# A change to a kernel

A Trainium2 kernel in Tile. Each change is traced through the code before it is run; then its result is given, and at the end why.

## The inputs

From the reference program:

~~~python
kernel_name = 'mk_macaron_d2_jaxref_r8_5292e3'
~~~

The reference program's inputs, by name, type and shape:

~~~text
L0_attn_x: float32 [2, 512, 512]
L0_attn_norm_w: float32 [512]
L0_attn_in_proj_w: float32 [18560, 512]
L0_attn_conv_w: float32 [10240, 4]
L0_attn_conv_b: float32 [10240]
L0_attn_dt_bias: float32 [128]
L0_attn_A_log: float32 [128]
L0_attn_Dp: float32 [128]
L0_attn_gnorm_w: float32 [8192]
L0_attn_out_proj_w: float32 [512, 8192]
L0_ffn_w1: int32 [5504, 64]
L0_ffn_s1: float32 [11008]
L0_ffn_w2: int32 [5504, 64]
L0_ffn_s2: float32 [11008]
L0_ffn_w3: int32 [5504, 64]
L0_ffn_s3: float32 [11008]
L1_attn_Wq: float32 [512, 512]
L1_attn_Wk: float32 [128, 512]
L1_attn_Wv: float32 [128, 512]
L1_attn_Wo: float32 [512, 512]
L1_ffn_Wq: float32 [64, 512]
L1_ffn_Wr: float32 [48, 64]
L1_ffn_aux_keys: float32 [128, 64]
L1_ffn_aux_values: float32 [128, 512]
L1_ffn_Wvd: float32 [32, 512]
L1_ffn_Wvu: float32 [512, 32]
L1_ffn_Wu1: float32 [128, 512]
L1_ffn_bu1: float32 [128]
L1_ffn_Wu2: float32 [1, 128]
L1_ffn_bu2: float32 [1]
L1_ffn_gate_w1: float32 []
L1_ffn_gate_bias: float32 []
L1_ffn_log_rel: float32 [128]
~~~

## The kernel

This version passes the check below. Parts that the changes do not touch are left out, as marked.

~~~python
from contextlib import ExitStack, contextmanager
import numpy as np
import concourse.bacc as bacc
import concourse.bass as bass
import concourse.tile as tile
from concourse import mybir
from concourse.bass_utils import run_bass_kernel_spmd as run_spmd
F32 = mybir.dt.float32
BF16 = mybir.dt.bfloat16
F32R = mybir.dt.float32r
I32 = mybir.dt.int32
AF = mybir.ActivationFunctionType
ALU = mybir.AluOpType
AX = mybir.AxisListType
P = 128
NB, S, D = 2, 512, 512
NT = NB * S // P
NC = S // P
KD = D // P
# ... lines 20 to 22 left out
NH, HP, NG = 128, 64, 8
# ... lines 24 to 26 left out
AH, AKV, HD = 32, 8, 16
BOT, RDIM, NSLOT, VB = 64, 48, 128, 32
BIG = 1e30
# ... lines 30 to 38 left out
class Kernel:
    def __init__(self, tc, ctx, a, out):
# ... lines 41 to 43 left out
        self.xpool = ctx.enter_context(tc.tile_pool(name="xpool", bufs=1))
        self.dram = ctx.enter_context(
            tc.tile_pool(name="scratch", bufs=1, space=bass.MemoryType.DRAM)
# ... lines 47 to 49 left out
        self.ident = masks[:, 0, :]
        self.upper = masks[:, 1, :]
        self.below = masks[:, 2, :]
# ... lines 53 to 63 left out
    def ssm_const(self):
        with self.tc.tile_pool(name="ssm_const", bufs=1) as pool:
            self.sc = pool
            self.small = pool.tile([P, 80 * 5 + 2 * NPT + KD], F32, name="small")
            self.later = pool.tile([P, S], F32, name="later")
# ... lines 69 to 71 left out
    def weights(self, name, w, w2):
        with (
            self.tc.tile_pool(name=f"w_{name}", bufs=w) as self.wpool,
            self.tc.tile_pool(name=f"w2_{name}", bufs=w2) as self.w2pool,
# ... lines 76 to 78 left out
    def banks(self, name, **tags):
        with ExitStack() as ctx:
            self.psum = {
                tag: ctx.enter_context(
                    self.tc.tile_pool(name=f"{name}_{tag}", bufs=n, space=bass.MemoryType.PSUM)
# ... lines 84 to 87 left out
    def ps(self, tag, shape, name):
        if tag not in self.psum:
            tag = "s"
        return self.psum[tag].tile(shape, F32, tag=tag, name=name)
# ... lines 92 to 99 left out
    def norm_parts(self, tag, each=None, gain=None):
        nc, pool = self.nc, self.npool
        mv = pool.tile([P, NT, 2], F32, tag="mv", name=f"mv_{tag}", bufs=2)
        rstd = pool.tile([P, NT], F32, tag="rstd", name=f"rstd_{tag}", bufs=2)
        hT = [
            self.xpool.tile([P, KD, S], F32, tag=f"hT{b}", name=f"hT{b}_{tag}")
            for b in range(NB)
        ]
        done = {}
        def start(t):
            st = pool.tile([P, 6], F32, tag="bnst", name=f"bnst_{tag}{t}", bufs=3)
            nc.vector.bn_stats(out=st, in_=self.x[t])
            nc.vector.bn_aggr(out=mv[:, t, :], in_=st)
            r = rstd[:, t : t + 1]
            nc.scalar.activation(r, mv[:, t, 1:2], AF.Sqrt, bias=self.eps[:, 0:1])
            nc.vector.reciprocal(r, r)
            h = pool.tile([P, D], F32, tag="h", name=f"h_{tag}{t}", bufs=3)
            nc.vector.tensor_scalar(
                out=h, in0=self.x[t], scalar1=mv[:, t, 0:1], scalar2=r,
                op0=ALU.subtract, op1=ALU.mult,
            )
            done[t] = h if each is None else each(t, h)
        def turn(t):
            h = done.pop(t)
            pt = self.ps("tr", [P, KD, P], f"hps_{tag}{t}")
            for k in range(KD):
                nc.tensor.transpose(pt[:, k, :], h[:, k * P : (k + 1) * P], self.ident)
            c = t % NC
            dst = hT[t // NC][:, :, c * P : (c + 1) * P]
            if gain is None:
                nc.scalar.copy(dst, pt)
            else:
                nc.vector.tensor_tensor(
                    out=dst, in0=pt, in1=gain.unsqueeze(2).to_broadcast([P, KD, P]), op=ALU.mult
                )
        return hT, start, turn
    def norm(self, tag, each=None, gain=None):
        hT, start, turn = self.norm_parts(tag, each, gain)
        for t in range(NT):
            start(t)
            turn(t)
        return hT
# ... lines 142 to 155 left out
    def unpack_in(self, pool, which, ht):
# ... lines 157 to 161 left out
        for half in range(2):
            rows = slice(half * 64, half * 64 + 64)
            nc.sync.dma_start(out=wi[rows], in_=q)
            nc.sync.dma_start(out=sc[rows], in_=s[half].partition_broadcast(64))
        wt = self.wpool.tile([P, KD, P], F32, tag="w", name=f"w{which}_{ht}")
        for half in range(2):
            rows = slice(half * 64, half * 64 + 64)
# ... lines 169 to 171 left out
    def unpack_out(self, pool, ht):
# ... lines 173 to 176 left out
        for qd in range(4):
            rows = slice(qd * 32, qd * 32 + 32)
# ... lines 179 to 185 left out
        wt = self.w2pool.tile([P, D], F32, tag="w2", name=f"w2_{ht}")
        nc.vector.tensor_tensor(out=wt, in0=wi, in1=sc, op=ALU.mult)
        return wt
    def ffn(self, n, then=None):
        tc, nc = self.tc, self.nc
        first = n == 0
# ... lines 192 to 208 left out
        with tc.tile_pool(name=f"ffn{n}", bufs=2) as pool:
            hT = self.norm(f"f{n}")
# ... lines 211 to 231 left out
            with self.in_order():
                parts = then() if then is not None else None
                for t in range(NT):
                    b, c = divmod(t, NC)
                    po = self.ps("mm", [P, D], f"fo{n}_{t}")
                    for ht in range(NHT):
                        nc.tensor.matmul(
                            po, lhsT=act[ht][:, b, c * P : (c + 1) * P], rhs=w2[ht],
# ... lines 240 to 245 left out
                    if parts is not None:
                        hT, start, turn = parts
# ... lines 248 to 254 left out
    def ssm(self, hT, start, turn):
        tc, nc = self.tc, self.nc
        self.hT, self.turn = hT, turn
        with ExitStack() as ctx:
            self.sp = ctx.enter_context(tc.tile_pool(name="ssm", bufs=1))
# ... lines 260 to 266 left out
            for n in range(len(self.steps) + 2):
                self.period(n)
    def ssm_norm(self):
        nc, small, a = self.nc, self.small, self.a
        nc.sync.dma_start(out=small, in_=a["ssm_small"])
        nc.sync.dma_start(out=self.later, in_=a["later"])
# ... lines 273 to 280 left out
        def each(t, h):
            nc.gpsimd.tensor_tensor(out=self.x[t], in0=self.x[t], in1=h, op=ALU.add)
            sq = self.sc.tile([P, D], F32, tag="sqn", name=f"sqn{t}", bufs=2)
            m = ms[:, t : t + 1]
            nc.scalar.activation(sq, h, AF.Square, accum_out=m)
            nc.scalar.activation(m, m, AF.Sqrt, bias=self.eps[:, 0:1], scale=1.0 / D)
# ... lines 287 to 289 left out
        return self.norm_parts("s", each, small[:, 400 + 2 * NPT :])
    def dt_z(self, b):
        nc, (z, e, o) = self.nc, self.zeo
        bs = slice(b * NC, (b + 1) * NC)
        pz = self.ps("mm" if b else "y", [P, NC, NH], f"pz{b}")
        for c in range(NC):
            for k in range(KD):
                nc.tensor.matmul(
                    pz[:, c, :], lhsT=self.hT[b][:, k, c * P : (c + 1) * P],
                    rhs=self.wdt[:, k, :], start=k == 0, stop=k == KD - 1,
                )
        nc.vector.tensor_tensor(
            out=z[:, bs, :], in0=pz, in1=self.bias[:, 0:1, :].to_broadcast([P, NC, NH]), op=ALU.add
        )
        nc.scalar.activation(e[:, bs, :], z[:, bs, :], AF.Abs)
        nc.scalar.activation(e[:, bs, :], e[:, bs, :], AF.Exp, scale=-1.0)
        nc.vector.tensor_scalar(
            out=o[:, bs, :], in0=e[:, bs, :], scalar1=1.0, scalar2=None, op0=ALU.add
        )
    def dt_log(self, b):
        nc = self.nc
        bs = slice(b * NC, (b + 1) * NC)
        z, e, o = (v[:, bs, :] for v in self.zeo)
        nc.scalar.activation(self.dt[:, bs, :], o, AF.Ln)
    def dt_over(self, b):
        nc = self.nc
        bs = slice(b * NC, (b + 1) * NC)
        z, e, o = (v[:, bs, :] for v in self.zeo)
        nc.vector.scalar_tensor_tensor(
            out=e, in0=o, scalar=-1.0, in1=e, op0=ALU.add, op1=ALU.subtract
        )
        nc.vector.reciprocal(o, o)
    def dt_rest(self, b):
        nc = self.nc
        bs = slice(b * NC, (b + 1) * NC)
# ... lines 325 to 327 left out
        nc.vector.tensor_tensor(out=dt, in0=dt, in1=e, op=ALU.subtract)
        nc.vector.scalar_tensor_tensor(
            out=dt, in0=z, scalar=0.0, in1=dt, op0=ALU.max, op1=ALU.add
# ... lines 331 to 335 left out
    def decay(self, b, name, tag):
        nc = self.nc
        bs = slice(b * NC, (b + 1) * NC)
        m = {"start": self.upper, "dt_end": self.below, "whole": self.ones}[name]
        pd = self.ps(tag, [P, NC, NH], f"pd_{name}{b}")
        nc.tensor.matmul(pd, lhsT=m, rhs=self.zeo[1][:, bs, :], start=True, stop=True)
        d = self.dec[name][:, bs, :]
        nc.scalar.activation(d, pd, AF.Exp)
        if name == "dt_end":
            nc.vector.tensor_tensor(out=d, in0=d, in1=self.dt[:, bs, :], op=ALU.mult)
    def row(self, b, i, tag):
        nc = self.nc
        z, e, o = self.zeo
        v, to = (z, e) if i else (e, o)
        pt = self.ps(tag, [P, NC, P], f"rt{i}_{b}")
        for c in range(NC):
            nc.tensor.transpose(pt[:, c, :], v[:, b * NC + c, :], self.ident)
        to = to[:, b * NC : (b + 1) * NC, :].rearrange("p c t -> p (c t)")
        nc.vector.tensor_copy(to, pt.rearrange("p c t -> p (c t)"))
        nc.sync.dma_start(out=self.rows[b][:, i, :], in_=to)
    def ssm_setup(self):
        nc, sp = self.nc, self.sp
        self.rows = [
            self.dram.tile([NH, 2, S], F32, name=f"rows{b}", tag=f"rows{b}") for b in range(NB)
# ... lines 360 to 366 left out
        nc.scalar.activation(self.bias[:, 1, :], self.bias[:, 1, :], AF.Exp)
        self.dt_z(0)
        self.turn(NT - 1)
        self.dt_z(1)
        for b in range(NB):
# ... lines 372 to 374 left out
        self.group_b(0, 0, late, "po")
        self.group_c(0, 0, late, "po")
# ... lines 377 to 380 left out
        self.decay(0, "start", "po")
        self.row(0, 0, "tr")
        self.decay(0, "whole", "po")
# ... lines 384 to 400 left out
    def project(self, wt, b, name, tag="mm"):
        p = self.ps(tag, [P, S], name)
        for k in range(KD):
            self.nc.tensor.matmul(
                p, lhsT=wt[:, k, :], rhs=self.hT[b][:, k, :], start=k == 0, stop=k == KD - 1
            )
        return p
    def first_tap(self, p, ct, name):
        w = self.convw[:, ct, :]
        acc = self.sp.tile([P, S], F32, tag="acc", name=f"acc_{name}", bufs=2)
        self.nc.scalar.activation(acc, p, AF.Identity, bias=w[:, 4:5], scale=w[:, 3:4])
        return p, w, acc, name
    def conv_taps(self, p, w, acc, name):
        for s in range(1, 4):
            self.nc.vector.scalar_tensor_tensor(
                out=acc[:, s:], in0=p[:, : S - s], scalar=w[:, 3 - s : 4 - s],
                in1=acc[:, s:], op0=ALU.mult, op1=ALU.add,
# ... lines 418 to 421 left out
    def silu(self, out, th, acc):
        self.nc.vector.scalar_tensor_tensor(
            out=out, in0=th, scalar=1.0, in1=acc, op0=ALU.add, op1=ALU.mult
# ... lines 425 to 429 left out
    def group_conv(self, g, b, late, tag, name, ot, ct, bufs):
        sh = self.sh.setdefault((g, b), {})
# ... lines 432 to 434 left out
        def first():
# ... lines 436 to 441 left out
        late.append((first, taps, end))
# ... lines 443 to 446 left out
    def group_bt(self, g, b):
        nc, sh = self.nc, self.sh[g, b]
        pt = self.ps("tr", [P, NC, P], f"bt{g}_{b}")
        for c in range(NC - 1):
            nc.tensor.transpose(pt[:, c, :], sh["BT"][:, c * P : (c + 1) * P], self.ident)
        sh["Btok"] = self.sp.tile([P, NC - 1, P], F32, tag="Btok", name=f"Btok{g}_{b}", bufs=2)
        nc.scalar.copy(sh["Btok"], pt[:, : NC - 1, :])
    def group_cb(self, g, b):
        nc, sh = self.nc, self.sh[g, b]
        pc = self.ps("tr", [P, NC, P], f"cb{g}_{b}")
        for c in range(NC):
            cs = slice(c * P, (c + 1) * P)
# ... lines 459 to 466 left out
    def within(self, cur):
        rows = self.sp.tile([P, 2, 2, S], F32, tag="rows", name=f"rows{cur.n}", bufs=2)
        self.nc.sync.dma_start(
            out=rows, in_=self.rows[cur.b][cur.h0 : cur.h0 + 2].partition_broadcast(P)
        )
        cur.M = []
        for i in range(2):
            m = self.sp.tile([P, S], F32, tag="M", name=f"M{cur.n}_{i}", bufs=4)
            self.nc.vector.tensor_tensor_scan(
                out=m, data0=rows[:, i, 0, :], data1=self.later, initial=0.0,
                op0=ALU.add, op1=ALU.mult,
            )
            cur.M.append(m)
        self.nc.scalar.activation(cur.M[0], cur.M[0], AF.Exp)
        cur.rows = rows
    def times_c(self, cur):
# ... lines 483 to 487 left out
        self.nc.gpsimd.tensor_tensor(
            out=cur.Cs, in0=sh["CT"][:, P:].unsqueeze(1).to_broadcast([P, 2, S - P]),
            in1=cur.rows[:, :, 1, P:], op=ALU.mult,
        )
    def period(self, n):
        nc, sp, a = self.nc, self.sp, self.a
        at = lambda i: self.steps[i] if 0 <= i < len(self.steps) else None
        cur, p1, p2 = at(n), at(n - 1), at(n - 2)
        late = []
        if p1 is not None:
# ... lines 498 to 500 left out
            nc.scalar.activation(v, p1.pg, AF.Tanh, scale=0.5)
            hc = sp.tile([P, NC, P], F32, tag="hc", name=f"hc{p1.n}", bufs=1)
            dt = self.dt[:, b * NC : b * NC + NC, h0 : h0 + 2]
            nc.vector.tensor_tensor(
                out=hc.rearrange(split, h=2), in0=p1.pt.rearrange(split, h=2),
# ... lines 506 to 508 left out
            for c in range(NC - 1):
                for i in range(2):
                    ch = slice(i * HP, (i + 1) * HP)
                    nc.scalar.mul(
                        hd[:, c, ch], p1.pt[:, c, ch],
# ... lines 514 to 516 left out
        if cur is not None:
# ... lines 518 to 523 left out
            if after is not None and q == PAIRS - 3:
                self.group_b(*after, late)
            if after is not None and q == PAIRS - 2:
                self.group_c(*after, late)
            if n == 1:
                self.within(p1)
                nc.scalar.activation(p1.M[1], p1.M[1], AF.Exp)
# ... lines 531 to 534 left out
        if p1 is not None:
            pst = self.ps("tr", [P, NC, P], f"st{p1.n}")
# ... lines 537 to 541 left out
            st = sp.tile([P, NC - 1, P], F32, tag="st", name=f"st{p1.n}", bufs=1)
            nc.scalar.copy(st[:, 0, :], pst[:, 0, :])
            for c in range(1, NC - 1):
                for i in range(2):
                    ch = slice(i * HP, (i + 1) * HP)
                    h = p1.h0 + i
                    nc.vector.scalar_tensor_tensor(
                        out=st[:, c, ch], in0=st[:, c - 1, ch],
                        scalar=self.dec["whole"][:, p1.b * NC + c, h : h + 1],
                        in1=pst[:, c, ch], op0=ALU.mult, op1=ALU.add,
                    )
        for one in late:
            one[0]()
        if p2 is not None:
            if p2.q == 0:
                self.po = [self.ps("po", [P, D], f"po{p2.n}_{c}") for c in range(NC)]
            for c in range(NC):
                nc.tensor.matmul(
                    self.po[c], lhsT=p2.yg[:, c * P : (c + 1) * P], rhs=self.wo[p2.ct],
                    start=p2.q == 0, stop=p2.q == PAIRS - 1,
                )
            if p2.q == PAIRS - 1:
# ... lines 564 to 570 left out
                nc.scalar.activation(
                    r, pr, AF.Sqrt, bias=self.eps[:, 1:2], scale=1.0 / (PAIRS * P)
                )
                nc.vector.reciprocal(r, r)
        if cur is not None and after is not None:
# ... lines 576 to 579 left out
        if cur is not None:
            if n > 0:
                nc.scalar.activation(cur.M[1], cur.M[1], AF.Exp)
            th = self.conv_taps(*conv)
            for one in late:
                one[1]()
# ... lines 586 to 589 left out
        if p2 is not None and p2.q == PAIRS - 1:
            for half in range(2):
                add = sp.tile([P, 2, D], F32, tag="ez"[half], name=f"add{p2.n}_{half}", bufs=1)
                for i in range(2):
                    c = 2 * half + i
                    nc.scalar.mul(add[:, i, :], self.po[c], r[:, c : c + 1])
                    x = self.x[p2.b * NC + c]
                    nc.gpsimd.tensor_tensor(out=x, in0=x, in1=add[:, i, :], op=ALU.add)
        if p1 is not None:
            py = self.ps("y", [P, S], f"py{p1.n}")
            for c in range(NC):
                cs = slice(c * P, (c + 1) * P)
                for i in range(2):
                    ch = slice(i * HP, (i + 1) * HP)
                    nc.tensor.matmul(
                        py[ch, cs], lhsT=hc[:, c, ch],
                        rhs=p1.M[i].rearrange("p (c t) -> p c t", c=NC)[:, c, :],
                        start=c == 0, stop=c == 0, skip_group_check=True,
                    )
            for c in range(1, NC):
                cs = slice(c * P, (c + 1) * P)
                for i in range(2):
                    ch = slice(i * HP, (i + 1) * HP)
                    nc.tensor.matmul(
                        py[ch, cs], lhsT=st[:, c - 1, ch],
                        rhs=p1.Cs[:, i, cs.start - P : cs.stop - P],
                        start=False, stop=True, skip_group_check=True,
                    )
            p1.yg = sp.tile([P, S], F32, tag="yg", name=f"yg{p1.n}", bufs=2)
            nc.vector.scalar_tensor_tensor(
                out=p1.yg, in0=p1.hid, scalar=self.skip[:, p1.ct : p1.ct + 1], in1=py,
                op0=ALU.mult, op1=ALU.add,
# ... lines 622 to 626 left out
            else:
                sq = sp.tile([P, S], F32, tag="sq", name=f"sq{p1.n}", bufs=1)
                nc.scalar.activation(sq, p1.yg, AF.Square)
                nc.gpsimd.tensor_tensor(out=self.ssum, in0=self.ssum, in1=sq, op=ALU.add)
            p1.ssum = self.ssum
            if p1.b == 0:
                wt = self.w2(a["w_out"][p1.ct], f"wo{p1.ct}")
                nc.scalar.mul(wt, wt, self.gnorm[:, p1.ct : p1.ct + 1])
                self.wo[p1.ct] = wt
        for one in late:
            one[2]()
        self.setup_later(n)
        if cur is not None:
# ... lines 640 to 643 left out
            cur.pt = self.ps("tr", [P, NC, P], f"ht{cur.n}")
            for c in range(NC):
                nc.tensor.transpose(
                    cur.pt[:, c, :], cur.hid[:, c * P : (c + 1) * P], self.ident
                )
    def memory_setup(self, pool):
        nc, a = self.nc, self.a
        m = self.m = {}
        for name, shape in (
            ("m_wq", [P, KD, BOT]), ("m_wr", [BOT, RDIM]), ("m_keys", [BOT, NSLOT]),
            ("m_vals", [P, KD, NSLOT]), ("m_wvd", [P, KD, VB]), ("m_wvu", [VB, D]),
            ("m_wu1", [P, KD, P]), ("m_cols", [P, 2]),
        ):
            m[name] = pool.tile(shape, F32, name=name)
# ... lines 658 to 668 left out
        nc.scalar.copy(m["rk"], p[:RDIM, :NSLOT])
# ... lines 670 to 676 left out
        nc.scalar.copy(vd, p[:VB, :NSLOT])
        p = self.ps("tr", [P, D], "p_vu")
        nc.tensor.matmul(p, lhsT=vd, rhs=m["m_wvu"], start=True, stop=True)
        m["slots"] = pool.tile([P, D], F32, name="m_slots")
        nc.scalar.copy(m["slots"], p)
    def memory(self, n):
        nc, m = self.nc, self.m
        with self.tc.tile_pool(name=f"mem{n}", bufs=1) as pool:
            mv2 = pool.tile([P, NT, 2], F32, name=f"mv2_{n}")
            def each(t, h):
                st = pool.tile([P, 6], F32, tag="bn2", name=f"bn2_{n}{t}", bufs=3)
                nc.vector.bn_stats(out=st, in_=h)
                nc.vector.bn_aggr(out=mv2[:, t, :], in_=st)
                nc.vector.scalar_tensor_tensor(
                    out=self.x[t], in0=h, scalar=0.5, in1=self.x[t], op0=ALU.mult, op1=ALU.add
                )
                return h
            hT = self.norm(f"m{n}", each)
# ... lines 695 to 697 left out
            nc.vector.tensor_reduce(out=tot, in_=lv, axis=AX.X, op=ALU.add)
            pt = self.ps("tr", [P, 1], f"ptot{n}")
            nc.tensor.matmul(pt, lhsT=self.ones, rhs=tot, start=True, stop=True)
            nc.vector.tensor_scalar(
                out=tot, in0=pt, scalar1=1.0 / (NB * S), scalar2=1e-6, op0=ALU.mult, op1=ALU.add
# ... lines 703 to 711 left out
            for b in range(NB):
                pz = self.ps("mm", [P, S], f"pz{n}_{b}")
                for k in range(KD):
                    nc.tensor.matmul(
                        pz, lhsT=m["m_wu1"][:, k, :], rhs=hT[b][:, k, :],
# ... lines 717 to 722 left out
                nc.vector.tensor_scalar(
                    out=th, in0=th, scalar1=0.044715, scalar2=1.0, op0=ALU.mult, op1=ALU.add
                )
                nc.vector.tensor_tensor(out=th, in0=th, in1=z, op=ALU.mult)
                nc.scalar.activation(th, th, AF.Tanh, scale=float(np.sqrt(2.0 / np.pi)))
                nc.vector.scalar_tensor_tensor(
                    out=th, in0=th, scalar=1.0, in1=z, op0=ALU.add, op1=ALU.mult
# ... lines 730 to 736 left out
                pq = self.ps("mm", [P, S], f"pq{n}_{b}")
                for k in range(KD):
                    nc.tensor.matmul(
                        pq[:BOT], lhsT=m["m_wq"][:, k, :], rhs=hT[b][:, k, :],
# ... lines 741 to 743 left out
                nc.scalar.copy(q, pq[:BOT])
# ... lines 745 to 747 left out
                nc.scalar.copy(rq, pr[:RDIM])
                pw = self.ps("tr", [P, NC, P], f"pw{n}_{b}")
                for c in range(NC):
                    t = b * NC + c
                    cs = slice(c * P, (c + 1) * P)
# ... lines 753 to 757 left out
                    sc, at = (
                        pool.tile([P, NSLOT], F32, tag=f"{x}", name=f"{x}{n}_{t}", bufs=2)
                        for x in ("sc", "at")
                    )
                    for i, (dst, size) in enumerate(((sc, RDIM), (at, BOT))):
                        nc.vector.scalar_tensor_tensor(
                            out=dst, in0=ps[:, i, :], scalar=1.0 / float(np.sqrt(size)),
                            in1=m["rel"], op0=ALU.mult, op1=ALU.add,
                        )
                    top = pool.tile([P, 8], F32, tag="top", name=f"top{n}_{t}", bufs=2)
                    rest = pool.tile([P, NSLOT], F32, tag="rest", name=f"rest{n}_{t}", bufs=2)
                    nc.vector.max(out=top, in_=sc)
                    nc.vector.match_replace(
                        out=rest, in_to_replace=top, in_values=sc, imm_value=-3e38
                    )
                    nc.vector.tensor_tensor(out=rest, in0=rest, in1=sc, op=ALU.is_equal)
                    nc.vector.scalar_tensor_tensor(
                        out=at, in0=rest, scalar=-BIG, in1=at, op0=ALU.mult, op1=ALU.add
                    )
                    nc.vector.tensor_reduce(
                        out=top[:, 0:1], in_=at, axis=AX.X, op=ALU.max, negate=True
                    )
                    nc.scalar.activation(
                        at, at, AF.Exp, bias=top[:, 0:1], accum_out=sums[:, t : t + 1]
                    )
                    nc.tensor.transpose(pw[:, c, :], at, self.ident)
                w = pool.tile([P, NC, P], F32, tag="wT", name=f"wT{n}_{b}", bufs=2)
                nc.scalar.copy(w, pw)
                wT.append(w)
            g = pool.tile([P, NT], F32, name=f"gate{n}")
            nc.scalar.activation(g, learned, AF.Tanh, bias=m["sc"][:, 0:1], scale=0.25)
            nc.vector.tensor_scalar(
                out=g, in0=g, scalar1=1.0, scalar2=1.25, op0=ALU.add, op1=ALU.mult
            )
            nc.vector.tensor_tensor(out=g, in0=g, in1=u, op=ALU.add)
            for one, two, op0, op1 in (
                (0.0, 5.0, ALU.max, ALU.min),
                (0.5, 1.0 / 1.5, ALU.subtract, ALU.mult),
                (0.0, 1.0, ALU.max, ALU.min),
            ):
                nc.vector.tensor_scalar(
                    out=g, in0=g, scalar1=one, scalar2=two, op0=op0, op1=op1
                )
            nc.scalar.activation(
                g, g, AF.Tanh, bias=m["sc"][:, 2:3], scale=m["sc"][:, 1:2]
            )
            nc.vector.tensor_scalar(
                out=g, in0=g, scalar1=1.0, scalar2=0.5, op0=ALU.add, op1=ALU.mult
            )
            nc.vector.scalar_tensor_tensor(
                out=g, in0=g, scalar=0.05, in1=g, op0=ALU.is_ge, op1=ALU.mult
            )
            nc.vector.reciprocal(sums, sums)
            nc.vector.scalar_tensor_tensor(
                out=g, in0=g, scalar=0.5, in1=sums, op0=ALU.mult, op1=ALU.mult
            )
            for t in range(NT):
                b, c = divmod(t, NC)
                po = self.ps("mm", [P, D], f"pmo{n}_{t}")
                nc.tensor.matmul(po, lhsT=wT[b][:, c, :], rhs=m["slots"], start=True, stop=True)
                nc.vector.scalar_tensor_tensor(
                    out=self.x[t], in0=po, scalar=g[:, t : t + 1], in1=self.x[t],
                    op0=ALU.mult, op1=ALU.add,
                )
    def attention(self):
        nc, a = self.nc, self.a
        with self.tc.tile_pool(name="attn", bufs=1) as pool:
            self.ap = pool
            self.rope = pool.tile([P, 4, S], F32, name="rope")
# ... lines 827 to 837 stand in the diff
            self.ws = [self.w(a["a_wqk"][t], f"a_wqk{t}") for t in range(5)]
# ... lines 839 to 845 stand in the diff
                for t in range(2)
            ]
            self.V = [pool.tile([P, NC, AKV, 32], F32, name=f"V{b}") for b in range(NB)]
            for v in self.V:
                nc.gpsimd.memset(v, 0.0)
                nc.gpsimd.memset(v[:, :, :, HD : HD + 1], 1.0)
            self.tops = [pool.tile([P, 4, 32], F32, name=f"top{i}") for i in range(NC)]
            for top in self.tops:
# ... lines 854 to 972 stand in the diff
                    pv[:, c], lhsT=self.hT[b][:, k, c * P : (c + 1) * P], rhs=self.wv[:, k, :],
# ... lines 974 to 1049 stand in the diff
        nc = self.nc
        pt = self.ps("s", [P, NC, 4, 32], f"po{b}_{t}")
        for c in range(NC):
            nc.tensor.transpose(
# ... lines 1054 to 1059 stand in the diff
            out=self.O[b][:, :, t, :].rearrange("p c (s d) -> p c s d", d=HD),
# ... lines 1061 to 1083 stand in the diff
        for t in range(NT):
            self.nc.sync.dma_start(out=self.out[t * P : (t + 1) * P, :], in_=self.x[t])
def body(tc, a, out):
    with ExitStack() as ctx:
        k = Kernel(tc, ctx, a, out)
        four = {"tr": 2, "mm": 2, "dd": 2, "y": 2}
        with k.ssm_const(), k.weights("a", 20, 12):
            with k.banks("psum_a", **four):
                parts = k.ffn(0, k.ssm_norm)
            k.ssm(*parts)
            with k.banks("psum_d", **four):
                k.ffn(1)
        with k.banks("psum_e", **four):
            k.memory_setup(ctx.enter_context(tc.tile_pool(name="memory", bufs=1)))
            k.memory(0)
        with k.banks("psum_b", pq=2, mx=2, av=1, s=1), k.weights("b", 6, 4):
            k.attention()
        with k.banks("psum_c", **four):
            k.memory(1)
        k.store()
def masks():
    i = np.arange(P)
    m = np.zeros((P, 4, P), np.float32)
    m[:, 0] = i[:, None] == i[None]
    m[:, 1] = i[:, None] <= i[None]
    m[:, 2] = i[:, None] > i[None]
    m[:, 3] = 1
    return m
def spreads():
    m = np.zeros((P, 7, P), np.float32)
    for s in range(0, P, HD):
        for d in range(HD // 2):
            m[s + d + HD // 2, 0, s + d] = -1
            m[s + d, 0, s + d + HD // 2] = 1
    for half in range(2):
        for s in range(4):
            for d in range(HD):
                i, o = 64 * half + HD * s + d, 32 * s + d
                m[i, 1 + 2 * half, o] = m[i, 2 + 2 * half, o + HD] = 1
                m[i, 5 + half, o] = m[i, 5 + half, o + HD] = 1
    return m
def picks():
    m = np.zeros((4, 32, 8, P), np.float32)
    for t in range(8):
        m[:, t, t] = 1
    return m.reshape(P, 8, P)
def rope():
    freq = np.float32(1.0) / np.float32(10000.0) ** (
        np.arange(0, HD, 2, dtype=np.float32) / np.float32(HD)
    )
    ang = np.outer(freq, np.arange(S, dtype=np.float32))
    head = np.stack([np.tile(f(ang), (2, 1)) for f in (np.cos, np.sin)], axis=1)
    head = np.concatenate([head * np.float32(0.25), head], axis=1)
    return np.tile(head, (P // HD, 1, 1)).astype(np.float32)
def w_tiles(w):
    o, i = w.shape
    return w.reshape(o // P, P, i // P, P).transpose(0, 3, 2, 1)
def pad_hidden(v, axis):
    to = [(0, 0)] * v.ndim
    to[axis] = (0, NHT * P - HID)
    return np.pad(v, to)
def layout(v):
    a = {"x": v["L0_attn_x"].reshape(NB * S, D), "masks": masks()}
    later = np.arange(P)[:, None] < np.arange(P)[None]
    a["later"] = np.tile(later, (1, NC)).astype(np.float32)
    for n in (1, 3):
        w = pad_hidden(v[f"L0_ffn_w{n}"].reshape(HID, KD, 64), 0)
# ... lines 1151 to 1154 left out
    w = pad_hidden(np.concatenate([w, w], axis=1).reshape(D, HID).T, 0)
    a["q2"] = w.reshape(NHT, P, D)
    s = np.repeat(v["L0_ffn_s2"], 2).reshape(D, HID // 32).T
    s = np.pad(s, ((0, NHT * 4 - HID // 32), (0, 0)))
    a["s2"] = s.reshape(NHT, 4, D)
    a["w_in"] = w_tiles(v["L0_attn_in_proj_w"])
    a["w_out"] = v["L0_attn_out_proj_w"].T.reshape(NPT, P, D)
# ... lines 1162 to 1171 left out
    def rows_in(w):
        return w.T.reshape(-1, P, w.shape[0]).transpose(1, 0, 2)
# ... lines 1174 to 1186 left out
    q = v["L1_attn_Wq"].reshape(AH, HD, D)[order].reshape(AH * HD, D)
# ... lines 1188 to 1191 left out
    a["a_future"][:, S - P :] = np.where(i[:, None] < i[None], -BIG, 0)
    a["a_wv"] = w_tiles(v["L1_attn_Wv"])[0]
    a["a_wo"] = v["L1_attn_Wo"].T.reshape(AH, HD, D)[order].reshape(KD, P, D)
    a["rope"] = rope()
    a["ssm_rows"] = np.stack([v["L0_attn_dt_bias"], v["L0_attn_A_log"]])
    return a
def kernel(**inputs):
# ... lines 1199 to 1201 left out
    for name, v in arrays.items():
        v = np.ascontiguousarray(v)
        given[f"in_{name}_dram"] = v
        aps[name] = nc.dram_tensor(
            f"in_{name}_dram", v.shape, mybir.dt.from_np(v.dtype), kind="ExternalInput"
        ).ap()
    out = nc.dram_tensor("out_0_dram", (NB * S, D), F32, kind="ExternalOutput").ap()
# ... lines 1209 to 1211 left out
    return r.results[0]["out_0_dram"].reshape(NB, S, D)
~~~

## The check

Each version is built for the chip and then run in the instruction-level simulator with its race detector on. The run must end, and the outputs must be finite and agree with the reference within bounds. A version can fail by a data race, a semaphore race, a deadlock, NaN or inf, wrong values, a read of memory that it has not written, or a refusal by the build. The simulator fills memory that was never written with NaN and refuses most reads of bytes that still belong to an earlier tile. Tile gives a tile its slot at its first write; tiles of one tag take their slots in the order in which the code first writes them, while other ready work may be reordered; a deadlock over slots is found when the kernel is built.

## Change 1, to the kernel above

~~~diff
--- before.py
+++ after.py
@@ -827,11 +827,6 @@
             nc.sync.dma_start(out=self.rope, in_=a["rope"])
             self.future = pool.tile([P, S], F32, name="future")
             nc.sync.dma_start(out=self.future, in_=a["a_future"])
-            self.mask = pool.tile([P, 2, P], BF16, name="mask")
-            nc.vector.tensor_copy(self.mask[:, 0, :], self.ident)
-            nc.vector.tensor_scalar(
-                out=self.mask[:, 1, :], in0=self.below, scalar1=-BIG, scalar2=None, op0=ALU.mult
-            )
             self.spread = pool.tile([P, 7, P], F32R, name="spread")
             self.pick = pool.tile([P, 8, P], F32R, name="pick")
             self.wv = self.w(a["a_wv"], "a_wv")
@@ -839,7 +834,7 @@
             nc.gpsimd.dma_start(out=self.spread, in_=a["a_spread"])
             nc.gpsimd.dma_start(out=self.pick, in_=a["a_pick"])
             self.awo = [self.w2(a["a_wo"][k], f"a_wo{k}") for k in range(KD)]
-            self.hT = self.norm("a")
+            self.hT, *norm = self.norm_parts("a")
             self.q2 = [pool.tile([P, NB, S], F32R, name=f"q2_{t}") for t in range(8)]
             self.k2 = [
                 [pool.tile([P, NB, S], F32R, name=f"k2_{t}{i}") for i in range(2)]
@@ -854,119 +849,148 @@
                 nc.gpsimd.memset(top, 0.0)
             self.mT, self.O = {}, {}
             with self.in_order():
-                self.attend()
-    def attend(self):
-        halves = [(b, half) for b in range(NB) for half in range(2)]
-        units = [
-            (b, 4 * half + t, i, x)
-            for b, half in halves for t in range(4) for i in range(NC) for x in range(2)
-        ]
-        def ahead(n):
-            for _ in range(min(n, len(units))):
-                b, t, i, x = one = units.pop(0)
-                self.maxima(*one)
-                if t % 4 == 3 and i == NC - 1 and x == 1:
-                    self.turn_maxima(b, t // 4)
-        steps = [(b, u) for b in range(NB) for u in (4, 0, 1, 2, 3)]
-        for n in range(len(steps) + 2):
-            self.project_step(steps, n)
-            if n >= 3:
-                ahead(4)
-        for b in range(NB):
-            self.O[b] = self.xpool.tile(
-                [P, NC, 8, 4 * HD], F32, tag=f"hT{b}", name=f"O{b}"
-            )
-        hs = [(b, t, j, x) for b in range(NB) for t in range(8) for j in range(NC) for x in range(2)]
-        later = []
-        for n in range(len(hs) + 2):
-            now, later = later, []
-            if n >= 2:
-                b, t, j, x = hs[n - 2]
-                self.weigh(b, t, j, x)
-                if (j, x) == (NC - 1, 1):
-                    later.append(lambda b=b, t=t: self.normalise(b, t))
-            if n < len(hs):
-                self.weights_of(*hs[n])
-            for one in now:
-                one()
-            ahead(1)
-            if n < len(hs) and hs[n][:2] == (1, 1):
-                _, _, j, x = hs[n]
-                (self.out_product if x else self.out_turn)(0, j, "s")
-        self.normalise(*hs[-1][:2]) if later else None
-        for c in range(NC + 1):
-            if c < NC:
-                self.out_turn(1, c, "s")
-            if c > 0:
-                self.out_product(1, c - 1, "mx")
+                self.attend(*norm)
+    def attend(self, start, turn):
+        for t in range(NC):
+            start(t)
+            turn(t)
+        tiles = [(b, t) for b in range(NB) for t in range(8)]
+        maxima = {
+            (0, 0): (0, 3), (0, 1): (0, 0, 1), (1, 0): (2, 3),
+            (2, 0): (0, 2), (2, 1): (2, 0, 1), (3, 0): (2, 2),
+        }
+        def measure(b, t, j, when):
+            if (j, when) in maxima:
+                self.maxima(b, t, *maxima[j, when])
+            if (j, when) == (3, 1) and t % 2:
+                self.turn_maxima(b, t // 2)
+        self.st, self.wt, self.oT = {}, {}, {}
+        first = [(0, u) for u in (4, 0, 1, 2, 3)] + [(1, 4)]
+        ahead = [(0, t, j, when) for t in range(2) for j in range(4) for when in range(2)]
+        for n in range(len(first) + 2):
+            for m, part in ((n, self.qk), (n - 1, self.rotate), (n - 2, self.spread_out)):
+                if 0 <= m < len(first):
+                    part(*first[m])
+                if n > 3:
+                    for one in ahead[:2 if m == n else 1]:
+                        measure(*one)
+                    del ahead[:2 if m == n else 1]
+            if n < NC:
+                start(NC + n)
+                turn(NC + n)
+            if n == 1:
+                self.project_values(0)
+        for one in ahead:
+            measure(*one)
+        jobs = {}
+        def job(at, t, j, f, *args):
+            jobs.setdefault((at, t, j), []).append((f, args))
+        for t, u in ((0, 0), (2, 1), (4, 2), (6, 3)):
+            job(0, t, 2, self.qk, 1, u, 0)
+            job(0, t, 3, self.qk, 1, u, 1)
+            job(0, t + 1, 0, self.rotate, 1, u)
+            job(0, t + 1, 2, self.spread_out, 1, u)
+        job(0, 1, 2, self.project_values, 1)
+        for c in range(NC):
+            job(1, c, 2, self.out_turn, 0, c, 0, KD)
+            job(1, c, 3, self.out_product, 0, c, 0, KD)
+        for c in range(NC):
+            t, j = divmod(4 * 6 + 2 + c, 4)
+            job(1, t, j, self.out_turn, 1, c, 0, KD - 1)
+            t, j = divmod(4 * 6 + 3 + c, 4)
+            job(1, t, j, self.out_product, 1, c, 0, KD - 1)
+        steps = [(b, t, j) for b, t in tiles for j in range(NC)]
+        for n in range(len(steps)):
+            b, t, j = steps[n]
+            to = tiles[n // NC + 2] if n // NC + 2 < len(tiles) else None
+            self.weights_of(b, t, j)
+            if to:
+                measure(*to, j, 0)
+            if n:
+                self.weigh(*steps[n - 1])
+            if j == 1 and n > NC:
+                self.normalise(*tiles[n // NC - 1])
+            for f, args in jobs.get(steps[n], ()):
+                f(*args)
+            if to:
+                measure(*to, j, 1)
+        self.weigh(*steps[-1])
+        self.normalise(*tiles[-1])
+        for c in range(NC):
+            self.out_turn(1, c, KD - 1, KD)
+        for c in range(NC):
+            self.out_product(1, c, KD - 1, KD)
     def parts(self, hi, lo, x):
         self.nc.scalar.copy(hi, x)
         self.nc.vector.tensor_tensor(out=lo, in0=x, in1=hi, op=ALU.subtract)
-    def project_step(self, steps, n):
+    def qk(self, b, u, half=None):
         nc, pool = self.nc, self.ap
-        tile = lambda tag, name, bufs, dt=F32R: pool.tile([P, S], dt, tag=tag, name=name, bufs=bufs)
-        if n == 0:
-            self.st = {}
-        if n < len(steps):
-            b, u = steps[n]
-            p = self.ps("pq", [P, 2, S], f"pqk{u}_{b}")
-            for k in range(KD):
-                nc.tensor.matmul(
-                    p[:, 0, :], lhsT=self.ws[u][:, k, :], rhs=self.hT[b][:, k, :],
-                    start=k == 0, stop=k == KD - 1,
-                )
-            self.st[n] = {"p": p}
-        if 0 <= n - 1 < len(steps):
-            b, u = steps[n - 1]
-            st = self.st[n - 1]
-            for i, x in enumerate(st["parts"]):
-                nc.tensor.matmul(
-                    st["p"][:, 1, :], lhsT=self.spread[:, 0, :], rhs=x, start=i == 0, stop=i == 1
-                )
-            f = 0 if u < 4 else 2
-            r = pool.tile([P, 2, S], F32, tag="w", name=f"r{u}_{b}", bufs=3)
-            for i in range(2):
-                nc.vector.tensor_tensor(
-                    out=r[:, i, :], in0=st["p"][:, i, :], in1=self.rope[:, f + i, :], op=ALU.mult
-                )
-            nc.gpsimd.tensor_tensor(out=r[:, 0, :], in0=r[:, 0, :], in1=r[:, 1, :], op=ALU.add)
-        if 0 <= n - 2 < len(steps):
-            b, u = steps[n - 2]
-            parts = self.st.pop(n - 2)["rparts"]
-            for half in range(2):
-                if u == 4:
-                    for i, x in enumerate(parts):
-                        pd = self.ps("mx" if half else ("av", "s")[i], [P, S], f"pd{u}_{b}_{half}{i}")
-                        nc.tensor.matmul(
-                            pd, lhsT=self.spread[:, 5 + half, :], rhs=x, start=True, stop=True
-                        )
-                        (nc.scalar.copy if i else nc.vector.tensor_copy)(
-                            self.k2[half][i][:, b, :], pd
-                        )
-                else:
-                    pd = self.ps(("av", "s")[half], [P, S], f"pd{u}_{b}_{half}")
-                    for i, x in enumerate(parts):
-                        nc.tensor.matmul(
-                            pd, lhsT=self.spread[:, 1 + 2 * half + i, :], rhs=x,
-                            start=i == 0, stop=i == 1,
-                        )
-                    nc.scalar.copy(self.q2[2 * u + half][:, b, :], pd)
-        if n < len(steps):
-            b, u = steps[n]
-            hi, lo = (tile(x, f"{x}{u}_{b}", 2) for x in ("hi", "lo"))
-            self.parts(hi, lo, p[:, 0, :])
-            self.st[n]["parts"] = hi, lo
-            if u == 0:
-                self.project_values(b)
-        if 0 <= n - 1 < len(steps):
-            b, u = steps[n - 1]
-            hi, lo = (tile("r" + x, f"r{x}{u}_{b}", 2) for x in ("hi", "lo"))
-            nc.scalar.copy(hi, r[:, 0, :])
-            nc.gpsimd.tensor_tensor(out=lo, in0=r[:, 0, :], in1=hi, op=ALU.subtract)
-            self.st[n - 1]["rparts"] = hi, lo
+        if not half:
+            shape, tag = ([P, 2, S], "pq") if half is None else ([P, S], "s")
+            p = self.ps(tag, shape, f"pqk{u}_{b}")
+            self.st[b, u] = {"two": p} if half is None else {"p": p}
+        st = self.st[b, u]
+        if half is None:
+            st["p"] = st["two"][:, 0, :]
+        ks = range(KD) if half is None else range(2 * half, 2 * half + 2)
+        for k in ks:
+            nc.tensor.matmul(
+                st["p"], lhsT=self.ws[u][:, k, :], rhs=self.hT[b][:, k, :],
+                start=k == 0, stop=k == KD - 1,
+            )
+        if half == 0:
+            return
+        hi, lo = (
+            pool.tile([P, S], F32R, tag=x, name=f"{x}{u}_{b}", bufs=2) for x in ("hi", "lo")
+        )
+        self.parts(hi, lo, st["p"])
+        f = 0 if u < 4 else 2
+        r = pool.tile([P, 2, S], F32, tag="r2", name=f"r{u}_{b}", bufs=2)
+        nc.vector.tensor_tensor(
+            out=r[:, 0, :], in0=st["p"], in1=self.rope[:, f, :], op=ALU.mult
+        )
+        st["parts"], st["r"] = (hi, lo), r
+    def rotate(self, b, u):
+        nc, pool = self.nc, self.ap
+        st = self.st[b, u]
+        p = st["two"][:, 1, :] if "two" in st else self.ps("s", [P, S], f"prot{u}_{b}")
+        for i, x in enumerate(st["parts"]):
+            nc.tensor.matmul(p, lhsT=self.spread[:, 0, :], rhs=x, start=i == 0, stop=i == 1)
+        f = 0 if u < 4 else 2
+        r = st["r"]
+        nc.vector.tensor_tensor(out=r[:, 1, :], in0=p, in1=self.rope[:, f + 1, :], op=ALU.mult)
+        nc.gpsimd.tensor_tensor(out=r[:, 0, :], in0=r[:, 0, :], in1=r[:, 1, :], op=ALU.add)
+        hi, lo = (
+            pool.tile([P, S], F32R, tag="r" + x, name=f"r{x}{u}_{b}", bufs=2)
+            for x in ("hi", "lo")
+        )
+        nc.scalar.copy(hi, r[:, 0, :])
+        nc.gpsimd.tensor_tensor(out=lo, in0=r[:, 0, :], in1=hi, op=ALU.subtract)
+        st["rparts"] = hi, lo
+    def spread_out(self, b, u):
+        nc = self.nc
+        parts = self.st.pop((b, u))["rparts"]
+        for half in range(2):
+            if u == 4:
+                for i, x in enumerate(parts):
+                    pd = self.ps("mx", [P, S], f"pd{u}_{b}_{half}{i}")
+                    nc.tensor.matmul(
+                        pd, lhsT=self.spread[:, 5 + half, :], rhs=x, start=True, stop=True
+                    )
+                    (nc.scalar.copy if i else nc.vector.tensor_copy)(
+                        self.k2[half][i][:, b, :], pd
+                    )
+            else:
+                pd = self.ps("mx", [P, S], f"pd{u}_{b}_{half}")
+                for i, x in enumerate(parts):
+                    nc.tensor.matmul(
+                        pd, lhsT=self.spread[:, 1 + 2 * half + i, :], rhs=x,
+                        start=i == 0, stop=i == 1,
+                    )
+                nc.scalar.copy(self.q2[2 * u + half][:, b, :], pd)
     def project_values(self, b):
         nc = self.nc
-        pv = self.ps("mx", [P, NC, AKV, HD], f"pv{b}")
+        pv = self.ps("s", [P, NC, AKV, HD], f"pv{b}")
         for c in range(NC):
             for k in range(KD):
                 nc.tensor.matmul(
@@ -974,76 +998,80 @@
                     start=k == 0, stop=k == KD - 1,
                 )
         nc.scalar.copy(self.V[b][:, :, :, :HD], pv)
-    def maxima(self, b, t, i, x):
-        nc = self.nc
-        nk = (i + 1) * P
-        ps = [self.ps("mx", [P, S], f"s{b}_{t}_{i}_{x}{y}") for y in range(2)]
+    def maxima(self, b, t, first, *tiles):
+        nc = self.nc
+        ps = [self.ps("mx", [P, S], f"s{b}_{t}_{tiles[0]}_{first + y}") for y in range(2)]
+        at, o = {}, 0
+        for i in tiles:
+            at[i] = slice(o, o + (i + 1) * P)
+            o += (i + 1) * P
         for j in range(2):
-            for y in range(2):
-                rows = slice(64 * x + 32 * y, 64 * x + 32 * y + 32)
-                nc.tensor.matmul(
-                    ps[y][:, :nk], lhsT=self.q2[t][rows, b, i * P : nk],
-                    rhs=self.k2[t // 4][j][rows, b, :nk], start=j == 0, stop=j == 1,
-                )
+            for i in tiles:
+                for y in range(2):
+                    rows = slice(32 * (first + y), 32 * (first + y) + 32)
+                    nc.tensor.matmul(
+                        ps[y][:, at[i]], lhsT=self.q2[t][rows, b, i * P : (i + 1) * P],
+                        rhs=self.k2[t // 4][j][rows, b, : (i + 1) * P],
+                        start=j == 0 and i == tiles[0], stop=j == 1 and i == tiles[-1],
+                        skip_group_check=True,
+                    )
         for y in range(2):
-            s = 2 * x + y
-            junk = self.ap.tile([P, S], F32, tag="junk", name=f"j{b}_{t}_{i}_{s}", bufs=2)
-            nc.vector.tensor_tensor_reduce(
-                out=junk[:, :nk], in0=ps[y][:, :nk], in1=self.future[:, S - nk :], scale=1.0,
-                scalar=-3e38, op0=ALU.add, op1=ALU.max, accum_out=self.tops[i][:, s, t : t + 1],
-            )
-    def turn_maxima(self, b, half):
-        nc = self.nc
-        pt = self.ps("s", [P, NC, P], f"pm{b}_{half}")
+            s = first + y
+            for i in tiles:
+                nk = (i + 1) * P
+                junk = self.ap.tile([P, S], F32, tag="junk", name=f"j{b}_{t}_{i}_{s}", bufs=2)
+                nc.vector.tensor_tensor_reduce(
+                    out=junk[:, :nk], in0=ps[y][:, at[i]], in1=self.future[:, S - nk :],
+                    scale=1.0, scalar=-3e38, op0=ALU.add, op1=ALU.max,
+                    accum_out=self.tops[i][:, s, t : t + 1],
+                )
+    def turn_maxima(self, b, u):
+        nc = self.nc
+        pt = self.ps("s", [P, NC, P], f"pm{b}_{u}")
         for i, top in enumerate(self.tops):
             nc.tensor.transpose(pt[:, i, :], top.rearrange("p s r -> p (s r)"), self.ident)
-        mT = self.mT[b, half] = self.ap.tile(
-            [P, S], F32R, tag="mT", name=f"mT{b}_{half}", bufs=2
-        )
+        mT = self.mT[b, u] = self.ap.tile([P, S], F32R, tag="mT", name=f"mT{b}_{u}", bufs=2)
         nc.vector.tensor_scalar(
             out=mT, in0=pt.rearrange("p c t -> p (c t)"), scalar1=-1.0, scalar2=None, op0=ALU.mult
         )
-    def weights_of(self, b, t, j, x):
+    def weights_of(self, b, t, j):
         nc = self.nc
         nq = S - j * P
         ks = slice(j * P, (j + 1) * P)
-        ps = self.ps("pq", [P, 2, S], f"w{b}_{t}_{j}_{x}")
-        for y in range(2):
-            nc.tensor.matmul(
-                ps[:, y, :P], lhsT=self.mask[:, 0, :], rhs=self.mask[:, 1, :],
-                start=True, stop=False, skip_group_check=True,
-            )
+        ps = [self.ps("pq", [P, 2, S], f"w{b}_{t}_{j}_{x}") for x in range(2)]
         for z in range(3):
-            for y in range(2):
-                rows = slice(64 * x + 32 * y, 64 * x + 32 * y + 32)
+            for s in range(4):
+                rows = slice(32 * s, 32 * s + 32)
                 l = self.pick[rows, t, :] if z == 2 else self.k2[t // 4][z][rows, b, ks]
                 r = (
-                    self.mT[b, t // 4][rows, j * P :]
+                    self.mT[b, t // 2][rows, j * P :]
                     if z == 2
                     else self.q2[t][rows, b, j * P :]
                 )
                 nc.tensor.matmul(
-                    ps[:, y, :nq], lhsT=l, rhs=r, start=False, stop=z == 2, skip_group_check=True
-                )
-        self.wt = getattr(self, "wt", {})
-        w = self.wt[b, t, j, x] = self.ap.tile(
-            [P, 2, S], F32, tag="w", name=f"w{b}_{t}_{j}_{x}", bufs=3
-        )
-        nc.scalar.activation(w[:, :, :nq], ps[:, :, :nq], AF.Exp)
-    def weigh(self, b, t, j, x):
-        nc = self.nc
-        if (j, x) == (0, 0):
+                    ps[s // 2][:, s % 2, :nq], lhsT=l, rhs=r, start=z == 0, stop=z == 2,
+                    skip_group_check=True,
+                )
+        w = self.wt[b, t, j] = self.ap.tile([P, 4, S], F32, tag="w", name=f"w{b}_{t}_{j}", bufs=2)
+        for x in range(2):
+            nc.scalar.activation(w[:, 2 * x : 2 * x + 2, :nq], ps[x][:, :, :nq], AF.Exp)
+        nc.gpsimd.affine_select(
+            out=w[:, :, :P], in_=w[:, :, :P], pattern=[[0, 4], [1, P]], compare_op=ALU.is_ge,
+            fill=0.0, base=0, channel_multiplier=-1,
+        )
+    def weigh(self, b, t, j):
+        nc = self.nc
+        if j == 0:
             self.av = self.ps("av", [P, S], f"av{b}_{t}")
-        w = self.wt.pop((b, t, j, x))
+        w = self.wt.pop((b, t, j))
         nq = S - j * P
-        for y in range(2):
-            s = 2 * x + y
+        for s in range(4):
             nc.tensor.matmul(
                 self.av[32 * s : 32 * s + 32, j * P :],
-                lhsT=self.V[b][:, j, t // 4 * 4 + s, :], rhs=w[:, y, :nq],
+                lhsT=self.V[b][:, j, t // 4 * 4 + s, :], rhs=w[:, s, :nq],
                 start=j == 0, stop=j == NC - 1,
             )
-        if (j, x) == (NC - 1, 1):
+        if j == NC - 1:
             self.oraw = self.ap.tile([P, S], F32, tag="oraw", name=f"oraw{b}_{t}", bufs=2)
             nc.scalar.copy(self.oraw, self.av)
     def normalise(self, b, t):
@@ -1054,6 +1082,8 @@
                 pt[:, c, :, :].rearrange("p s d -> p (s d)"), self.oraw[:, c * P : (c + 1) * P],
                 self.ident,
             )
+        if b not in self.O:
+            self.O[b] = self.xpool.tile([P, NC, 8, 4 * HD], F32, tag=f"hT{b}", name=f"O{b}")
         r = self.ap.tile([P, NC, 4], F32, tag="r", name=f"r{b}_{t}", bufs=2)
         nc.vector.reciprocal(r, pt[:, :, :, HD])
         nc.vector.tensor_tensor(
@@ -1061,23 +1091,22 @@
             in0=pt[:, :, :, :HD],
             in1=r.unsqueeze(3).to_broadcast([P, NC, 4, HD]), op=ALU.mult,
         )
-    def out_turn(self, b, c, tag):
+    def out_turn(self, b, c, k0, k1):
         nc = self.nc
         o = self.O[b][:, c].rearrange("p t d -> p (t d)")
-        pt = self.ps(tag, [P, KD, P], f"pot{b}_{c}")
-        for k in range(KD):
+        pt = self.ps("s", [P, KD, P], f"pot{b}_{c}_{k0}")
+        for k in range(k0, k1):
             nc.tensor.transpose(pt[:, k, :], o[:, k * P : (k + 1) * P], self.ident)
-        self.oT = getattr(self, "oT", {})
-        oT = self.oT[b, c] = self.ap.tile([P, KD, P], F32, tag="oT", name=f"oT{b}_{c}", bufs=2)
-        nc.scalar.copy(oT, pt)
-    def out_product(self, b, c, tag):
+        oT = self.oT[b, c] = self.ap.tile(
+            [P, KD, P], F32, tag="oT", name=f"oT{b}_{c}_{k0}", bufs=4
+        )
+        nc.scalar.copy(oT[:, k0:k1, :], pt[:, k0:k1, :])
+    def out_product(self, b, c, k0, k1):
         nc = self.nc
         oT = self.oT.pop((b, c))
-        po = self.ps(tag, [P, D], f"pao{b}_{c}")
-        for k in range(KD):
-            nc.tensor.matmul(
-                po, lhsT=oT[:, k, :], rhs=self.awo[k], start=k == 0, stop=k == KD - 1
-            )
+        po = self.ps("mx", [P, D], f"pao{b}_{c}_{k0}")
+        for k in range(k0, k1):
+            nc.tensor.matmul(po, lhsT=oT[:, k, :], rhs=self.awo[k], start=k == k0, stop=k == k1 - 1)
         xt = self.x[b * NC + c]
         nc.vector.tensor_tensor(out=xt, in0=po, in1=xt, op=ALU.add)
     def store(self):
~~~

### Trace

1. The diff, in order.
- `attention`: `self.mask` goes; `self.norm("a")` becomes `norm_parts("a")`, with `start` and `turn` passed to `attend`.
- `attend`: new schedule, with `maxima` table, `ahead`, `jobs`.
- `project_step` splits into `qk`, `rotate`, `spread_out`; PSUM tags `pq`, `s`, `mx`; new SBUF tag `r2` (2 × 4096 B).
- `project_values`: PSUM tag `mx` to `s`.
- `maxima`: several query tiles packed in one bank.
- `turn_maxima`: per pair `u = t // 2`.
- `weights_of`: four heads at once, two `pq` tiles; `w` becomes [P, 4, S] × 2; masking by `affine_select` after Exp.
- `weigh`: four heads per call. `normalise`: creates `O[b]`.
- `out_turn`, `out_product`: range `k0:k1`; `oT` bufs 2 to 4.

2. Normalisation. Does any projection read an unwritten part of `hT`? The first loop does `start(t)`, `turn(t)` for t = 0..3, so hT[0] is whole before `qk(0, 4)` at n = 0. Tiles 4..7 are turned at n = 0..3; `qk(1, 4)` comes at n = 5. `turn` asks for tag "tr", which `ps` maps to "s" since the attention banks are pq, mx, av, s. hT[1] is complete two trips early.

3. The first pipeline. n runs 0..7. `spread_out(0,4)` comes at n = 2 (k2, b = 0), `spread_out(0,0)` at n = 3 (q2[0], q2[1]). `ahead` holds 2 × 4 × 2 = 16 entries and is drained at n = 4..7 by 2 + 1 + 1 each, 16 in all. Its maxima read q2[0], q2[1] and k2[0], all written by n = 3. Last is (0,1,3,1), where t is odd, so `turn_maxima(0, 0)` runs.

4. `pq` in that phase: a [P, 2, S] tile is two banks, bufs 2. The tile of n is written in `qk` and last read in `rotate` at n + 1, so at most two are live. `hi`, `lo`, `rhi`, `rlo`, `r2` have two buffers and the same one-trip lifetimes.

5. Does the split `qk` deadlock on tag `s`, which has one slot? `half == 0` at (0, t, 2), t = 0, 2, 4, 6, writes k = 0, 1 and returns; `half == 1` at (0, t, 3) writes k = 2, 3 and its readers free the bank. Between them in program order stand `measure(*to, 2, 1)` (mx), `weights_of` (pq), `measure(*to, 3, 0)` (mx) and `weigh` (av). `normalise` needs j == 1, and `turn_maxima` needs (3, 1) with odd t, while `to` here is t + 2, even. `project_values(1)` sits at (0, 1, 2), `rotate` at (0, t+1, 0). No other `s` tile falls in the gap.

6. Packed maxima. Entry (0, 0, 1) gives at[0] = 0:128 and at[1] = 128:384, inside 512. `start` is set only for `j == 0 and i == tiles[0]`. The Trainium skill's PSUM page says a first matmul clears the written bits of the whole bank on the quadrants written, and a later matmul without that flag overwrites where the bit is clear. So i = 1, j = 0 overwrites, and the j = 1 matmuls add in both ranges. The two y heads, in different row tiles, use different `ps` tiles, thus different banks. The table covers tiles 3, 0, 1, 2 for heads 0, 1 and 2, 3, all by (3, 0), before `turn_maxima` at (3, 1).

7. `mT` lifetime. Tile index m measures m + 2. mT(0,1) is written at the end of tile 1, while mT(0,0) is in use; mT(0,2) at the end of tile 3 replaces mT(0,0), last read by tile 1. Two slots suffice. `pick[rows, t, :]` selects row 32s + t; other rows hold zeros from `memset(top, 0.0)` or older finite maxima, multiplied by zero.

8. Batch 1 data. Its maxima for t = 0, 1 are asked at tiles (0,6), (0,7); q2[0], q2[1] for b = 1 come from `spread_out(1, 0)` at (0,1,2), k2 from n = 7 of the first loop. `spread_out(1, 3)` at (0,7,2) precedes the measure of (1,6), done during (1,4). The reads follow the writes.

9. `weights_of`. Each of four heads has its own bank: `ps[s // 2][:, s % 2]`. Two `pq` tiles fill both slots; the previous step's two Exp reads stand earlier, so the slots return. z = 0 starts, z = 2 stops. The output partition is the key, the free index the query. `affine_select` computes query − partition >= 0, keeping query >= key, the causal side, on the first 128 columns, which are the diagonal block. Operands are SBUF, which GpSimd may touch. Without the old additive mask, could Exp overflow? Masked scores minus the causal maximum would have to exceed about 88; with head width 16 and 0.25 scaling of normed inputs that is possible only with large weights, which the lines do not show. The fill is a selection, so the value is replaced by 0.

10. `weigh` follows the next step's `weights_of`; `w` has two slots, w(n − 1) is consumed before w(n + 1) is written. `oraw` of a tile is set at its j = 3 weigh, which runs at the next tile's j = 0; `normalise` runs at j = 1, before `self.oraw` is replaced.

11. Does `O[b]` overwrite a live `hT`? O[0] is first written at n = 5; hT[0] was last read in the first loop. O[1] is first written in (1,1,1); hT[1] was last read by `qk(1, 3, 1)` at (0,6,3). Both occupy 8192 B.

12. Outputs. `out_turn(0, 0)` at (1,0,2) follows `normalise(0, 7)` at (1,0,1). `out_turn(1, c, 0, 3)` starts at (1,6,2) and needs t = 0..5; `normalise(1, 5)` runs at (1,6,1). The last k runs after `normalise(1, 7)`, with four `oT` tiles live and bufs 4. Each pair pops key (b, c) once before it is set again; x receives both partial sums.

13. Space. Attention tiles: rope 8192, future 2048, spread 3584, pick 4096, q2 32768, k2 16384, V 8192, tops 2048, hi/lo/rhi/rlo 16384, r2 8192, w 16384, junk 4096, mT 4096, oraw 4096, r 128, oT 8192, together 138880 B, up 15872. With weights 20480, x and hT about 32768, norm about 6432, masks 2048 and memory tiles about 12000, the sum nears 212600 against about 212992. Several of these allocations are left out, so the total cannot be formed; this stays open.

14. Weighing. No ordering, slot or value fault follows from the printed lines. The riskiest new access is the two-part `qk` holding the single `s` bank; the `j == 1` test and `t % 2` test keep others out. The remaining risks are space and an overflowing Exp. A pass is expected.

Verdict before the run: it passes the check (chance of passing: 77 in 100).

### Result

The version produced NaN or inf.

~~~text
NonfiniteError: dt.float32@w0_0_0_0_15206_set:[[1024, 128], [1, 1024]]_acted has 23 nonfinite elements, 0.017547607421875%
~~~

## Trying a fix

Step 9 found it. `w0_0_0_0` is `ps[0]`, shape [P, 2, S]; Exp gave 23 nonfinite of 128 × 1024 values. `affine_select` acts too late. Masked scores need a bound before Exp; a clamp there keeps the mask matmuls away.

~~~diff
--- before.py
+++ after.py
@@ -1055,4 +1055,7 @@
         w = self.wt[b, t, j] = self.ap.tile([P, 4, S], F32, tag="w", name=f"w{b}_{t}_{j}", bufs=2)
         for x in range(2):
+            nc.vector.tensor_scalar(
+                out=ps[x][:, :, :P], in0=ps[x][:, :, :P], scalar1=30.0, scalar2=None, op0=ALU.min
+            )
             nc.scalar.activation(w[:, 2 * x : 2 * x + 2, :nq], ps[x][:, :, :nq], AF.Exp)
         nc.gpsimd.affine_select(
~~~

Only the first P columns hold masked keys; with scores at most 30, Exp stays near 1e13 and `affine_select` then writes 0. Causal scores lie near or below 0 after the maximum is subtracted, so the clamp leaves them alone. No tile or slot is added, and VectorE may write fp32 PSUM in place. The remaining risk is a later fault, such as wrong values in the new output schedule, that the stop hid. A pass is likely. Chance of passing: 86 in 100.

The patched version passed the check.

The pass confirms that Exp on raw masked scores was the fault. The clamp bounds those scores before Exp and keeps the change's `affine_select`, so it cures the overflow, though the patched version was not run on a chip. It gives up a direct path from the last matmul to Exp: two VectorE passes over PSUM now stand there in each step. The run shows neither how far allowed scores lie below 30 nor whether a lower bound would do.

## Why change 1 failed

A select after Exp cannot stop Exp from overflowing, and subtracting a maximum bounds only the entries that it covers. `maxima` adds `self.future` before it takes the maximum, so future keys stay unbounded. Before the change, `self.mask` put -1e30 on them before Exp. Chip harm is unclear: the select writes 0.0 over those entries before `weigh` reads them, which would leave a finite output.

The trace in hindsight. Step 9 asked the right question, "Without the old additive mask, could Exp overflow?", and closed it with "possible only with large weights" and "The fill is a selection, so the value is replaced by 0". The first assumes small scores without a bound, and the 0.25 in `rope` gives none, since it multiplies learned projections. The second comes too late for a run that stops at a nonfinite activation result.

Step 14's "No ordering, slot or value fault follows from the printed lines" passes over the missing bound, which the printed lines do show, though it did list an overflowing Exp as a risk. Step 13's byte count of the attention tiles recounts correctly, and space was not the failure. The patched version passes with the new schedule, the packed maxima and the select all kept, which leaves the missing bound before Exp as the fault.

To carry over. When a causal mask moves from before Exp to after it, check whether the subtracted maximum covers the masked entries. If it covers only allowed ones, Exp can overflow in the masked ones, and a later select does not prevent that intermediate inf.
